# A change to a kernel

A Trainium2 kernel in raw Bass. Each change is traced through the code before it is run; then its result is given, and at the end why.

## The inputs

From the reference program:

~~~python
kernel_name = 'mk_flamingo_gated_d4_seqx_r8_579d6e'
~~~

The reference program's inputs, by name, type and shape:

~~~text
x: float32 [4, 256, 128]
ctx_1024: float32 [4, 64, 128]
mask_Bx1x1xS2_ff0: float32 [4, 1, 1, 64]
mask_SxS_bc0: bool [256, 256]
g_xattn: float32 [4]
g_ffn: float32 [4]
L0_xattn_query_kernel: float32 [16, 128, 64]
L0_xattn_key_kernel: float32 [16, 128, 64]
L0_xattn_value_kernel: float32 [16, 128, 64]
L0_xattn_projection_kernel: float32 [16, 64, 128]
L0_xattn_projection_bias: float32 [128]
L0_ffn_W1: float32 [512, 128]
L0_ffn_b1: float32 [512]
L0_ffn_W2: float32 [128, 512]
L0_ffn_b2: float32 [128]
L0_ffn_scale: float32 []
L1_xattn_WQ: float32 [128, 1024]
L1_xattn_bQ: float32 [1024]
L1_xattn_WK: float32 [128, 1024]
L1_xattn_bK: float32 [1024]
L1_xattn_WV: float32 [128, 1024]
L1_xattn_bV: float32 [1024]
L1_xattn_WO: float32 [1024, 128]
L1_xattn_bO: float32 [128]
L1_ffn_expert_tokens: float32 [8, 128]
L1_ffn_W1: float32 [8, 128, 512]
L1_ffn_b1: float32 [8, 512]
L1_ffn_W2: float32 [8, 512, 512]
L1_ffn_b2: float32 [8, 512]
L1_ffn_W3: float32 [8, 512, 128]
L1_ffn_b3: float32 [8, 128]
L2_xattn_Wq: float32 [128, 128]
L2_xattn_bq: float32 [128]
L2_xattn_Wk: float32 [128, 128]
L2_xattn_bk: float32 [128]
L2_xattn_Wv: float32 [128, 128]
L2_xattn_bv: float32 [128]
L2_ffn_gate_w: float32 [8, 128]
L2_ffn_gate_up_proj: float32 [8, 1024, 128]
L2_ffn_down_proj: float32 [8, 128, 512]
L3_xattn_Wq: float32 [128, 128]
L3_xattn_Wk: float32 [128, 128]
L3_xattn_Wv: float32 [128, 128]
L3_xattn_hist_W: float32 [128, 256]
L3_xattn_hist_b: float32 [256]
L3_xattn_hist_ln_g: float32 [256]
L3_xattn_hist_ln_b: float32 [256]
L3_xattn_ctx_W1: float32 [256, 64]
L3_xattn_ctx_b1: float32 [64]
L3_xattn_ctx_W2: float32 [64, 1]
L3_xattn_ctx_b2: float32 [1]
L3_xattn_kg_W1: float32 [256, 128]
L3_xattn_kg_b1: float32 [128]
L3_xattn_kg_ln_g: float32 [128]
L3_xattn_kg_ln_b: float32 [128]
L3_xattn_kg_W2: float32 [128, 144]
L3_xattn_kg_b2: float32 [144]
L3_xattn_proj_W: float32 [128, 128]
L3_xattn_proj_b: float32 [128]
L3_ffn_router_w: float32 [8, 128]
L3_ffn_gate_w: float32 [8, 128, 256]
L3_ffn_up_w: float32 [8, 128, 256]
L3_ffn_down_w: float32 [8, 256, 128]
~~~

## The kernel

This version passes the check below. Parts that the changes do not touch are left out, as marked.

~~~python
import numpy as np
import concourse.bass as bass
from concourse import mybir
from contextlib import ExitStack, nullcontext
F32 = mybir.dt.float32
BF16 = mybir.dt.bfloat16
I32 = mybir.dt.int32
U32 = mybir.dt.uint32
U8 = mybir.dt.uint8
ALU = mybir.AluOpType
ACT = mybir.ActivationFunctionType
AX = mybir.AxisListType.X
# ... lines 13 to 15 left out
NT = T // P
C = 64
EPS = 1e-5
class Tally:
    def __init__(self, sem):
        self.sem, self.n, self.top, self.mark = sem, 0, None, 0
    def add(self, instruction, by=1):
        instruction.then_inc(self.sem, by)
        self.n += by
        return instruction
# ... lines 26 to 32 left out
    def wait(self, engine):
        engine.wait_ge(self.sem, self.now())
class Together:
    current = None
    def __init__(self, nc):
        self.nc, self.scopes, self.block = nc, [], nc.Block()
    def __enter__(self):
        Together.current = self
        self.opened = self.block.__enter__()
        return self.opened
    def __exit__(self, *error):
        Together.current = None
        self.block.__exit__(*error)
        for scope in reversed(self.scopes):
            scope.free()
class Scope:
    def __init__(self, nc, name):
        self.nc, self.name, self.stack, self.sems = nc, name, ExitStack(), []
    def __enter__(self):
        self.stack.__enter__()
        if Together.current:
            Together.current.scopes.append(self)
        return self
    def __exit__(self, *error):
        if not Together.current:
# ... lines 58 to 76 left out
    def block(self):
        return nullcontext(Together.current.opened) if Together.current else self.nc.Block()
def row(ap):
    return ap.rearrange("(a n) -> a n", a=1)
def setup(nc, a, keep, heads0):
    with Scope(nc, "setup") as s:
        gates_raw = s.sb("gates_raw", [P, 2 * B])
        ctx = s.sb("ctx", [P, 2, D])
        ps = s.psum("ps", [P, 2, 512])
        ctx_loaded, gates_loaded = s.sem("ctx_loaded"), s.sem("gates_loaded")
        zeroed, identity_made, ctx_turned = s.sem("zeroed"), s.sem("identity_made"), s.sem("ctx_turned")
        ctx_kept, gates_made, half_made = s.sem("ctx_kept"), s.sem("gates_made"), s.sem("half_made")
        with s.block() as block:
            @block.sync
            def _(sp):
                sp.dma_start(ctx[:], a["ctx_1024"].rearrange("(u b) k d -> (b k) u d", u=2)).then_inc(ctx_loaded, 16)
                sp.dma_start(gates_raw[:, 0:B], row(a["g_xattn"]).to_broadcast([P, B])).then_inc(gates_loaded, 16)
                sp.dma_start(gates_raw[:, B:2 * B], row(a["g_ffn"]).to_broadcast([P, B])).then_inc(gates_loaded, 16)
                sp.dma_start(keep.x[:], a["x"].rearrange("b (u p) d -> p (b u) d", p=P)).then_inc(keep.x_loaded, 16)
                heads0.load(sp)
            @block.gpsimd
            def _(pool):
                pool.iota(keep.iota[:], pattern=[[1, P]], base=0, channel_multiplier=0,
                          allow_small_or_imprecise_dtypes=True)
                pool.iota(keep.iota_tiles[:], pattern=[[P, NT]], base=0, channel_multiplier=0,
                          allow_small_or_imprecise_dtypes=True)
                pool.iota(keep.token[:], pattern=[[P, NT]], base=0, channel_multiplier=1,
                          allow_small_or_imprecise_dtypes=True)
                pool.memset(keep.identity[:], 0.0).then_inc(zeroed, 1)
                pool.memset(keep.neg_half[:], -0.5).then_inc(half_made, 1)
                pool.wait_ge(zeroed, 1)
                pool.affine_select(out=keep.identity[:], in_=keep.identity[:], compare_op=ALU.not_equal, fill=1.0,
                                   base=0, pattern=[[-1, P]], channel_multiplier=1).then_inc(identity_made, 1)
            @block.scalar
            def _(act):
                act.wait_ge(gates_loaded, 32)
                act.activation(keep.gates[:], gates_raw[:], ACT.Tanh).then_inc(gates_made, 1)
            @block.tensor
            def _(pe):
                pe.wait_ge(ctx_loaded, 16)
                pe.wait_ge(identity_made, 1)
                for u in range(2):
                    pe.transpose(ps[:, u, 0:P], ctx[:, u, :], keep.identity[:]).then_inc(ctx_turned, 1)
            @block.vector
            def _(dve):
                for u in range(2):
                    dve.wait_ge(ctx_turned, u + 1)
                    dve.tensor_copy(keep.ctx_t[:, u * P:(u + 1) * P], ps[:, u, 0:P]).then_inc(ctx_kept, 1)
class RowStats:
    def __init__(self, keep, s):
        self.keep = keep
        self.stats, self.moments = s.sb("stats", [P, NT, 6]), s.sb("moments", [P, NT, 2])
        self.var_eps, self.rstd = s.sb("var_eps", [P, NT]), s.sb("rstd", [P, NT])
        self.stats_made, self.moments_made = s.sem("stats_made"), s.sem("moments_made")
        self.var_ready, self.rstd_ready = s.sem("var_ready"), s.sem("rstd_ready")
# ... lines 132 to 138 stand in the diff
        dve.wait_ge(self.moments_made, NT)
        dve.tensor_scalar(self.var_eps[:], self.moments[:, :, 1], EPS, None, ALU.add).then_inc(self.var_ready, 1)
    def gpsimd(self, pool):
        pool.wait_ge(self.var_ready, 1)
        pool.tensor_tensor(self.rstd[:], self.var_eps[:], self.keep.neg_half[:, 0:NT], ALU.pow)\
            .then_inc(self.rstd_ready, 1)
class HeadWeights:
    def __init__(self, s, weights, biases, out_bias):
        self.weights, self.biases, self.out_bias = weights, biases, out_bias
        self.wq, self.wk, self.wv = (s.sb(n, [P, 16 * C]) for n in ("wq", "wk", "wv"))
        self.wo = s.sb("wo", [P, 8, D])
        self.bias_rows = s.sb("bias_rows", [24, P])
        self.out_bias_rows = s.sb("out_bias_rows", [P, D])
        self.loaded, self.bias_loaded = s.sem("loaded"), s.sem("bias_loaded")
        self.out_bias_loaded, self.wo_loaded = s.sem("out_bias_loaded"), s.sem("wo_loaded")
    def load(self, sp):
        for to, w in zip((self.wq, self.wk, self.wv), self.weights[:3]):
            if len(w.shape) == 3:
                sp.dma_start(to[:].rearrange("i (h o) -> i h o", o=C), w.rearrange("h i o -> i h o"))\
# ... lines 158 to 166 left out
        sp.dma_start(self.out_bias_rows[:], row(self.out_bias).to_broadcast([P, D])).then_inc(self.out_bias_loaded, 16)
def head_operands(nc, keep, name, w, scale, scores_rhs, values_rhs, score_bias, load_ahead=None):
    pairs = 8
    with Scope(nc, name) as s:
        wq, wk, wv, wo, bias_rows, biases = w.wq, w.wk, w.wv, w.wo, w.bias_rows, w.biases
# ... lines 172 to 182 left out
        with s.block() as block:
            @block.sync
            def _(sp):
# ... lines 186 to 188 left out
                if load_ahead:
                    load_ahead(sp)
# ... lines 191 to 194 left out
            def _(pe):
                def project(p):
# ... lines 197 to 201 left out
                    pe.transpose(ps[:, 2 + u, 0:P], wq[:, cols], keep.identity[:]).then_inc(sem["wq_turned"], 1)
# ... lines 203 to 205 left out
                def fold(p):
# ... lines 207 to 213 left out
                    for e in range(2):
                        rows = slice(e * C, (e + 1) * C)
                        mm = pe.matmul(ps[:, 4 + e, 0:256], wq_t[rows, u, :], k_t[rows, u, :], start=True, stop=True)
                        if biases:
                            mm = pe.matmul(ps[:, 4 + e, 256:512], bias[rows, p:p + 1].to_broadcast([C, P]),
                                           k_t[rows, u, :], start=True, stop=True)
# ... lines 220 to 261 left out
            def _(dve):
# ... lines 263 to 266 left out
                def keep_kv(p):
                    u = p % 2
                    dve.wait_ge(sem["kv_made"], p + 1)
                    if p >= 2:
                        dve.wait_ge(sem["scores_made"], 2 * (p - 1))
                    bk = bias[:, pairs + p:pairs + p + 1] if biases else 0.0
                    dve.tensor_scalar(k_t[:, u, :], ps[:, u, 0:256], bk, None, ALU.add).then_inc(sem["k_kept"], 1)
                    if p >= 2:
                        dve.wait_ge(sem["values_made"], p - 1)
                    for e in range(2):
                        rows = slice(e * C, (e + 1) * C)
                        bv = bias[rows, 2 * pairs + p:2 * pairs + p + 1] if biases else 0.0
                        dve.tensor_scalar(v_diag[rows, u, :, e, :],
                                          ps[rows, u, 256:512].rearrange("r (b k) -> r b k", b=B), bv, None, ALU.add)\
                            .then_inc(sem["v_kept"], 1)
                dve.wait_ge(sem["diag_zeroed"], 1)
                keep_kv(0)
                for p in range(pairs):
                    if p + 1 < pairs:
                        keep_kv(p + 1)
                    dve.wait_ge(sem["values_made"], p + 1)
# ... lines 288 to 294 stand in the diff
    with Scope(nc, name) as s:
        moments, rstd = rows.moments, rows.rstd
        xn = s.sb("xn", [P, 2, D])
        xn_t = s.sb("xn_t", [P, 2, P])
        q_t = s.sb("q_t", [P, 2, P]) if query else xn_t
        e = s.sb("e", [P, 2, heads, C])
        probs_t = s.sb("probs_t", [P, 2, pairs, P])
        top = s.sb("top", [P, 2, heads])
        total = s.sb("total", [P, 2, heads])
        inverse = s.sb("inverse", [P, 2, heads])
        change = s.sb("change", [P, 2, D])
        ps_scores = s.psum("ps_scores", [P, 2, heads, C])
        ps_turned = s.psum("ps_turned", [P, 2, 4, P])
        ps_out = s.psum("ps_out", [P, 512])
        ps_xn = s.psum("ps_xn", [P, 512])
        names = ["xn_ready", "xn_turned",
                 "xn_kept", "q_made", "q_kept", "scores_made", "top_found", "biased", "centred", "exp_done", "total_made",
                 "inverse_made", "probs_ready", "probs_turned", "probs_kept", "out_made", "change_made", "x_done"]
        sem = {n: s.sem(n) for n in names}
        with s.block() as block:
            @block.gpsimd
            def _(pool):
                def normalise(t, u):
                    pool.wait_ge(sem["inverse_made"], t + 1)
                    pool.tensor_tensor(e[:, u], e[:, u], inverse[:, u, :, None].to_broadcast([P, heads, C]), ALU.mult)\
                        .then_inc(sem["probs_ready"], 1)
                if not own_columns:
# ... lines 322 to 327 stand in the diff
                    pe.wait_ge(sem["xn_ready"], t + 1)
                    if not first:
                        pe.wait_ge(sem["xn_kept"], t)
                    if query and not first:
                        pe.wait_ge(sem["q_kept"], t)
                    pe.transpose(ps_xn[:, 0:P], xn[:, u, :], keep.identity[:]).then_inc(sem["xn_turned"], 1)
                def queries(t, u):
                    if query:
                        pe.wait_ge(sem["xn_kept"], t + 1)
                        pe.matmul(ps_xn[:, P:2 * P], query[0], xn_t[:, u, :], start=True, stop=True)\
                            .then_inc(sem["q_made"], 1)
                def scores(t, u, b, first=False):
                    pe.wait_ge(sem["q_kept" if query else "xn_kept"], t + 1)
                    if not first:
                        pe.wait_ge(sem["centred"], t - 1)
                    for half in range(2):
                        mm = pe.matmul(ps_scores[:, u, 8 * half:8 * half + 8, :].rearrange("p h k -> p (h k)"),
                                       q_t[:, u, :], scores_rhs[:, b, 512 * half:512 * half + 512],
                                       start=True, stop=True)
                    mm.then_inc(sem["scores_made"], 1)
# ... lines 348 to 388 left out
            def _(act):
# ... lines 390 to 394 left out
                def keep_q(t, u, first=False):
                    if query:
# ... lines 397 to 399 left out
                        act.activation(q_t[:, u, :], ps_xn[:, P:2 * P], ACT.Identity, bias=query[1],
                                       scale=query_scale)\
# ... lines 402 to 433 left out
            def _(dve):
                dve.wait_ge(rows.rstd_ready, 1)
# ... lines 436 to 466 left out
                def update(t, u):
# ... lines 468 to 485 left out
                    dve.scalar_tensor_tensor(out=xt, in0=change[:, u, :], scalar=gate, in1=xt, op0=ALU.mult,
# ... lines 487 to 506 left out
EXPERTS, CHOSEN = 8, 2
TILES = CHOSEN * NT + EXPERTS - 1
SLOTS = TILES * P
class Routes:
    def __init__(self, nc, s, name, before=0):
        self.before, self.gathers_before = before, [16 * before * len(range(u, TILES, 4)) for u in range(4)]
        self.weight = s.sb(f"{name}_weight", [P, CHOSEN, NT])
        self.slot = s.sb(f"{name}_slot", [P, CHOSEN, NT], U32)
# ... lines 515 to 518 left out
def route(nc, keep, name, routes, router, gate, weighted):
    with Scope(nc, name) as s:
# ... lines 521 to 524 left out
        best_at, best_f = s.sb("best_at", [P, NT, 8], U32), s.sb("best_f", [P, CHOSEN, NT])
        chosen, any_chosen = s.sb("chosen", [P, CHOSEN, NT, EXPERTS]), s.sb("any_chosen", [P, NT, EXPERTS])
        before = s.sb("before", [P, P])
# ... lines 528 to 534 left out
        picked, slot_f = s.sb("picked", [P, CHOSEN, NT, EXPERTS]), s.sb("slot_f", [P, CHOSEN, NT])
        slot_i = s.sb("slot_i", [P, 3, CHOSEN * NT], I32)
        place_f = s.sb("place_f", [P, 2, CHOSEN * NT])
        at_row = s.sb("at_row", [P, CHOSEN * NT, P], mybir.dt.float16)
        is_tile = s.sb("is_tile", [P, CHOSEN * NT, TILES])
        at_tile = s.sb("at_tile", [P, CHOSEN * NT, TILES], mybir.dt.float16)
# ... lines 541 to 547 left out
        with s.block() as block:
# ... lines 549 to 556 left out
            def _(pool):
# ... lines 558 to 563 left out
                pool.affine_select(out=before[:], in_=ones[:], compare_op=ALU.is_gt, fill=0.0, base=0,
                                   pattern=[[1, P]], channel_multiplier=-1).then_inc(sem["cut"], 1)
            @block.tensor
            def _(pe):
# ... lines 568 to 581 left out
                pe.matmul(ps[:, 4, 0:NT * EXPERTS], before[:], flat, start=True, stop=True)
# ... lines 583 to 585 left out
                for n in range(CHOSEN * NT):
                    mm = pe.matmul(ps[:, 5, 0:TILES], at_row[:, n, :], at_tile[:, n, :], start=(n == 0),
                                   stop=(n == CHOSEN * NT - 1))
# ... lines 589 to 598 left out
            def _(dve):
# ... lines 600 to 614 left out
                then(dve.tensor_copy(best_f[:], best_at[:, :, 0:CHOSEN].rearrange("p t k -> p k t")))
                for k in range(CHOSEN):
# ... lines 617 to 620 left out
                if weighted:
# ... lines 622 to 624 left out
                    then(dve.tensor_scalar(routes.weight[:, 0, :], gap[:], gate, None, ALU.mult))
                    steps.add(dve.tensor_tensor(routes.weight[:, 1, :], grown[:], routes.weight[:, 0, :], ALU.mult))
                else:
                    steps.add(dve.tensor_scalar(routes.weight[:], keep.neg_half[:, 0:CHOSEN * NT].rearrange(
                        "p (k t) -> p k t", k=CHOSEN), gate, -1.0, ALU.mult, ALU.mult))
# ... lines 630 to 650 left out
                for k in range(CHOSEN):
# ... lines 652 to 660 left out
                n = CHOSEN * NT
# ... lines 662 to 665 left out
                for k in range(CHOSEN):
# ... lines 667 to 681 left out
def pairs_of_tiles(engine, first, last, step):
    pairs = (last - first + 1) // 2
    with engine.Fori(0, pairs) as i:
# ... lines 685 to 688 left out
def expert_index(engine, routes, j):
    return engine.value_load(routes.expert_of[0:1, bass.ds(j, 1)], min_val=0, max_val=EXPERTS - 1)
# ... lines 691 to 1014 left out
                        j = 1 + 2 * i + u
                        keep_slots(j + 2, 1 - u)
                        multiply(j + 1, u)
                        keep_result(j - 1, u, i, first)
                steady(0, True)
                with dve.Fori(1, (TILES - 3) // 2) as i:
                    steady(i, False)
                j = TILES - 2
                multiply(j + 1, 0)
                keep_result(j - 1, 0, (j - 1) // 2)
                keep_result(j, 1, j // 2)
                keep_result(j + 1, 0, (j + 1) // 2)
class Combine:
    def __init__(self, keep, s, routes, out=None):
        self.keep, self.routes, self.out = keep, routes, out
        self.mine = s.sb("mine", [P, CHOSEN, NT, D])
        self.added, self.stored = s.sem("added"), s.sem("stored")
    def gather(self, pool):
        for t in range(NT):
            for k in range(CHOSEN):
                pool.indirect_dma_start(self.mine[:, k, t, :], None, self.routes.results,
                                        bass.IndirectOffsetOnAxis(ap=self.routes.slot[:, k, t:t + 1], axis=0))\
                    .then_inc(self.keep.got[CHOSEN * t + k], 16)
# ... lines 1038 to 1045 stand in the diff
                for k in range(CHOSEN):
                    dve.wait_ge(self.keep.got[CHOSEN * t + k], 16 * (routes.before + 1))
                    if k:
                        dve.wait_ge(self.added, CHOSEN * t + k)
# ... lines 1050 to 1055 stand in the diff
                for b in range(B):
                    sp.wait_ge(self.added, 2 * CHOSEN * (b + 1))
                    sp.dma_start(self.out[b].rearrange("(u p) d -> p u d", p=P), x[:, 2 * b:2 * b + 2, :])\
                        .then_inc(self.stored, 16)
                sp.wait_ge(self.stored, 16 * B)
def turn_gated_weights(nc, a, keep, name, gate_up, down, w_in, w_out):
    width = down.shape[2]
    jobs = []
    for e in range(EXPERTS):
        for n in range(2 * width // 512):
            jobs.append((gate_up[:, e, 4 * n:4 * n + 4, :], w_in[:, e, 512 * n:512 * n + 512]))
        jobs.append((down[:, e, :].rearrange("o (c k) -> o c k", k=P), w_out[:, e, :, :].rearrange("k c o -> k (c o)")))
    with Scope(nc, name) as s:
        ps = s.psum("ps", [P, 2, 512])
        turned, kept = s.sem("turned"), s.sem("kept")
        with s.block() as block:
            @block.tensor
            def _(pe):
                for e, n in enumerate(keep.raw_loaded):
                    pe.wait_ge(n, 16)
# ... lines 1076 to 1087 left out
class ConvWeights:
# ... lines 1089 to 1097 left out
    def load(self, a, sp):
        def rows_of(v, rows, n):
            return row(a[v]).to_broadcast([rows, n])
# ... lines 1101 to 1113 left out
def conv_kernels(nc, keep, name, w, taps, gather):
    heads, wide, inner = 16, 2 * D, 64
    with Scope(nc, name) as s:
# ... lines 1117 to 1119 left out
        stats, moments, rstd = s.sb("stats", [P, 2, 6]), s.sb("moments", [P, 2, 2]), s.sb("rstd", [P, 2, 1])
# ... lines 1121 to 1136 left out
        with s.block() as block:
            @block.gpsimd
            def _(pool):
# ... lines 1140 to 1148 left out
                gather(pool)
# ... lines 1150 to 1214 left out
            def _(dve):
# ... lines 1216 to 1222 left out
                for u in range(2):
                    steps.add(dve.bn_stats(stats[:, u, :], eh[:, u, :]))
                steps.wait(dve)
                for u in range(2):
                    steps.add(dve.bn_aggr(moments[:, u, :], stats[:, u, :]))
# ... lines 1228 to 1260 left out
                then(dve.bn_stats(kp_stats[:], kp[:]))
# ... lines 1262 to 1285 left out
def conv_attention_any_mask(nc, a, keep, name, taps, gate):
    heads, wide = 16, 8
    scale = float(wide) ** -0.5
    with Scope(nc, name) as s:
        ps = s.psum("ps", [P, 8, 512])
        norm = Normed(s, keep, ps[:, 0], ps[:, 1])
        wq, wk, wv, proj = (s.sb(n, [P, D]) for n in ("wq", "wk", "wv", "proj"))
# ... lines 1293 to 1309 left out
        with s.block() as block:
            @block.sync
            def _(sp):
                with sp.If(keep.mask_is_odd(sp) > 0):
                    for to, w in zip((wq, wk, wv, proj), ("Wq", "Wk", "Wv", "proj_W")):
# ... lines 1315 to 1342 left out
            def _(pe):
                with pe.If(keep.mask_is_odd(pe) > 0):
# ... lines 1345 to 1349 left out
                    with pe.Fori(0, B) as b:
                        xt = norm.xt[:, bass.ds(2 * b, 2), :].rearrange("p t k -> p (t k)")
                        pe.wait_ge(sem["x_done"], b + 1)
                        pe.matmul(ps[:, 2, 0:S], wq[:], xt, start=True, stop=True)
# ... lines 1354 to 1411 left out
            def _(dve):
                with dve.If(keep.mask_is_odd(dve) > 0):
# ... lines 1414 to 1425 left out
                    with dve.Fori(0, B) as b:
# ... lines 1427 to 1481 left out
                        dve.scalar_tensor_tensor(out=xb, in0=change[:], scalar=gate, in1=xb, op0=ALU.mult, op1=ALU.add)\
                            .then_inc(sem["x_done"], 1)
def check_mask(nc, a, keep, name):
    with Scope(nc, name) as s:
        mask_u8, given, causal = s.sb("mask_u8", [P, 2, S], U8), s.sb("given", [P, 2, S]), s.sb("causal", [P, 2, S])
        ones, off = s.sb("ones", [P, 1]), s.sb("off", [P, 1])
        ps = s.psum("ps", [1, 1])
        names = ["loaded", "ones_set", "causal_set", "causal_made", "steps", "off_ready", "off_counted", "flagged"]
        sem = {n: s.sem(n) for n in names}
        with s.block() as block:
            @block.sync
            def _(sp):
                sp.dma_start(mask_u8[:], a["mask_SxS_bc0"].rearrange("(u i) j -> i u j", i=P)).then_inc(sem["loaded"], 16)
            @block.gpsimd
            def _(pool):
                pool.memset(ones[:], 1.0).then_inc(sem["ones_set"], 1)
                pool.memset(causal[:], 1.0).then_inc(sem["causal_set"], 1)
                pool.wait_ge(sem["causal_set"], 1)
                pool.affine_select(out=causal[:], in_=causal[:], compare_op=ALU.is_ge, fill=0.0, base=-1,
                                   pattern=[[-P, 2], [1, S]], channel_multiplier=-1).then_inc(sem["causal_made"], 1)
            @block.tensor
            def _(pe):
                pe.wait_ge(sem["ones_set"], 1)
                pe.wait_ge(sem["off_ready"], 1)
                pe.matmul(ps[:], off[:], ones[:], start=True, stop=True).then_inc(sem["off_counted"], 1)
            @block.vector
            def _(dve):
                steps = Tally(sem["steps"])
                dve.wait_ge(sem["loaded"], 16)
                steps.add(dve.tensor_copy(given[:], mask_u8[:]))
                steps.wait(dve)
                dve.wait_ge(sem["causal_made"], 1)
                steps.add(dve.tensor_tensor(given[:], given[:], causal[:], ALU.not_equal))
                steps.wait(dve)
                dve.tensor_reduce(off[:], given[:].rearrange("p u j -> p (u j)"), AX, ALU.max)\
                    .then_inc(sem["off_ready"], 1)
                dve.wait_ge(sem["off_counted"], 1)
                dve.tensor_scalar(keep.odd_mask[:], ps[:], 1.0, None, ALU.min).then_inc(sem["flagged"], 1)
                dve.wait_ge(sem["flagged"], 1)
def conv_attention_causal(nc, a, keep, name, taps, gate):
# ... lines 1522 to 1527 left out
    with Scope(nc, name) as s:
# ... lines 1529 to 1531 left out
        wq, wk, wv, proj, bias = (s.sb(n, [P, D]) for n in ("wq", "wk", "wv", "proj", "bias"))
# ... lines 1533 to 1560 left out
        jobs = ([("keys", 0, g, "dve_read") for g in range(G)] + [("queries", 0, g, "act_read") for g in range(G)]
                + [("q_f", half, 0, "act_read") for half in range(2)] + [("k_f", half, 0, "dve_read") for half in range(2)]
                + [("v", half, before, "act_read") for before in range(2) for half in range(2)]
# ... lines 1564 to 1574 left out
        def spread_keys(engine, steps, ready, b):
            if b >= 2:
                engine.wait_ge(sem["scores_made"], G * 3 * (b - 1))
            if b >= 2:
                engine.wait_ge(ready, G * (b - 1))
            for c in range(3):
                tap = row_taps[:, b * G:(b + 1) * G, c:c + 1].to_broadcast([rows3, G, S])
                to = one_shift if c else keys_summed
                steps.add(engine.tensor_tensor(to[:], keys[:, :, b, c:c + S], tap, ALU.mult))
                steps.wait(engine)
                if c:
                    steps.add(engine.tensor_tensor(keys_summed[:], keys_summed[:], one_shift[:], ALU.add))
                    steps.wait(engine)
            for g in range(G):
                engine.tensor_tensor(keys_apart[:, b % 2, g], keys_summed[:, g:g + 1].to_broadcast([rows3, R, S]),
# ... lines 1590 to 1592 left out
        with s.block() as block:
            @block.sync
            def _(sp):
                with sp.If(keep.mask_is_odd(sp) < 1):
                    for to, w in zip((wq, wk, wv, proj), ("Wq", "Wk", "Wv", "proj_W")):
# ... lines 1598 to 1601 left out
            def _(pool):
                with pool.If(keep.mask_is_odd(pool) < 1):
# ... lines 1604 to 1651 left out
                    def near_values(b, t):
# ... lines 1653 to 1659 left out
                        for below_by, rows in enumerate((v, v_before)):
                            near_steps.add(pool.tensor_tensor(
                                near_v[:, n % 4, below_by], rows[:, n],
# ... lines 1663 to 1697 left out
            def _(pe):
                with pe.If(keep.mask_is_odd(pe) < 1):
# ... lines 1700 to 1704 left out
                    for n, (what, half, which, _) in enumerate(jobs):
# ... lines 1706 to 1713 left out
                        elif what in ("q_f", "k_f"):
                            mm = pe.matmul(bank(n), (wq if what == "q_f" else wk)[:], of_batches, start=True, stop=True)
# ... lines 1716 to 1802 left out
            def _(act):
                with act.If(keep.mask_is_odd(act) < 1):
# ... lines 1805 to 1824 left out
                    def misc(use):
# ... lines 1826 to 1835 left out
                        else:
                            act.activation(change[:, 2 * b:2 * b + 2].rearrange("p t k -> p (t k)"), ps[:, 6, 0:2 * D],
                                           ACT.Copy, scale=gate).then_inc(sem["misc_read"], 1)
# ... lines 1839 to 1871 left out
            def _(dve):
                with dve.If(keep.mask_is_odd(dve) < 1):
                    norm.vector(dve)
                    dve.wait_ge(sem["loaded"], 80)
                    for n, w in enumerate((wq, wk)):
# ... lines 1877 to 1956 left out
                    def gather(n):
# ... lines 1958 to 1980 left out
                    for n in range(len(units)):
                        if n + 1 < len(units):
                            centre(n + 1)
                        if n == 0:
                            dve.wait_ge(norm.xn_ready, NT)
                            dve.scalar_tensor_tensor(out=keep.x[:], in0=bias[:, None, :].to_broadcast([P, NT, D]),
                                                     scalar=gate, in1=keep.x[:], op0=ALU.mult, op1=ALU.add)\
                                .then_inc(sem["biased_x"], 1)
                        gather(n)
# ... lines 1990 to 1992 left out
                            normalise(n)
                        if n % 3 == 1 and n // 3 + 2 < B:
                            products_of(n // 3 + 2)
                    normalise(len(units) - 1)
class Keep:
    def __init__(self, nc, s):
        self.x = s.sb("x", [P, NT, D])
        self.ctx_t = s.sb("ctx_t", [P, B * C])
        self.identity = s.sb("identity", [P, P])
        self.gates = s.sb("gates", [P, 2 * B])
        self.neg_half = s.sb("neg_half", [P, 16])
        self.iota = s.sb("iota", [P, P])
        self.iota_tiles = s.sb("iota_tiles", [P, NT])
        self.token = s.sb("token", [P, NT])
        self.odd_mask = s.sb("odd_mask", [1, 1], I32)
        self.x_loaded = s.sem("x_loaded")
        self.routes = [Routes(nc, s, f"ffn{n + 1}", n) for n in range(3)]
        self.gathered = [s.gpsimd_dma_sem(f"gathered{u}") for u in range(4)]
        self.got = [s.gpsimd_dma_sem(f"got{k}{t}") for t in range(NT) for k in range(CHOSEN)]
# ... lines 2012 to 2018 stand in the diff
        wk, wv = s.sb("wk", [P, D]), s.sb("wv", [P, D])
        ctx_twice = s.sb("ctx_twice", [P, B, 2, C])
        bias_k, head_mask, k_t = s.sb("bias_k", [P, 1]), s.sb("head_mask", [P, heads]), s.sb("k_t", [P, B * C])
        ps = s.psum("ps", [P, 2, 512])
        names = ["weights_loaded", "bias_loaded", "mask_loaded", "ones_set", "lower_cut", "mask_made", "k_made",
                 "k_kept", "v_made", "rhs_zeroed", "v_kept", "k_spread", "ones_placed", "q_scaled", "ctx_doubled",
                 "out_bias_loaded"]
        sem = {n: s.sem(n) for n in names}
        with s.block() as block:
            @block.sync
            def _(sp):
                sp.dma_start(wk[:], a["L2_xattn_Wk"]).then_inc(sem["weights_loaded"], 16)
                sp.dma_start(wv[:], a["L2_xattn_Wv"]).then_inc(sem["weights_loaded"], 16)
                sp.dma_start(wq[:], a["L2_xattn_Wq"]).then_inc(sem["weights_loaded"], 16)
                sp.dma_start(score_bias[:].rearrange("p b k -> p (b k)"),
                             a["mask_Bx1x1xS2_ff0"].rearrange("b x y k -> (x y) (b k)").to_broadcast([P, B * C]))\
                    .then_inc(sem["mask_loaded"], 16)
                sp.wait_ge(sem["mask_loaded"], 16)
                for to, v in ((bias_k, "L2_xattn_bk"), (bias_q, "L2_xattn_bq")):
                    sp.dma_start(to[:], a[v].rearrange("(p c) -> p c", c=1)).then_inc(sem["bias_loaded"], 16)
                sp.dma_start(out_bias_rows[:], row(a["L2_xattn_bv"]).to_broadcast([P, D]))\
# ... lines 2040 to 2046 stand in the diff
                pool.memset(values_rhs[:], 0.0).then_inc(sem["rhs_zeroed"], 1)
                pool.wait_ge(sem["ones_set"], 1)
                pool.affine_select(out=head_mask[:], in_=head_mask[:], compare_op=ALU.is_ge, fill=0.0, base=0,
                                   pattern=[[-wide, heads]], channel_multiplier=1).then_inc(sem["lower_cut"], 1)
                pool.wait_ge(sem["lower_cut"], 1)
                pool.affine_select(out=head_mask[:], in_=head_mask[:], compare_op=ALU.is_ge, fill=0.0, base=wide - 1,
                                   pattern=[[wide, heads]], channel_multiplier=-1).then_inc(sem["mask_made"], 1)
                pool.wait_ge(sem["rhs_zeroed"], 1)
                pool.wait_ge(sem["mask_made"], 1)
                for e in range(2):
                    if e:
                        pool.wait_ge(sem["ones_placed"], e)
                    pool.memset(values_rhs[e * C:(e + 1) * C, :, :, 2 * wide + e:2 * wide + e + 1], 1.0)\
                        .then_inc(sem["ones_placed"], 1)
                pool.wait_ge(sem["ones_placed"], 2)
                gather(pool)
            @block.tensor
            def _(pe):
                pe.wait_ge(sem["weights_loaded"], 48)
# ... lines 2066 to 2072 left out
            def _(act):
                act.wait_ge(sem["bias_loaded"], 32)
                act.activation(bias_q[:], bias_q[:], ACT.Copy, scale=scale).then_inc(sem["q_scaled"], 1)
                act.wait_ge(sem["v_made"], 1)
                act.wait_ge(sem["rhs_zeroed"], 1)
                for e in range(2):
                    rows = slice(e * C, (e + 1) * C)
                    act.activation(values_rhs[rows, :, :, e * wide:(e + 1) * wide],
                                   ps[rows, 1, :].rearrange("r (b p e d) -> r b p e d", b=B, e=2, d=wide)[:, :, :, e, :],
# ... lines 2082 to 2096 left out
class Normed:
    def __init__(self, s, keep, bank_a, bank_b, padded=False):
        self.keep, self.banks, self.padded = keep, (bank_a, bank_b), padded
        self.xn, self.xt = s.sb("xn", [P, NT, D]), s.sb("xt", [P, B, S + 2] if padded else [P, NT, P])
        self.stats, self.moments = s.sb("stats", [P, NT, 6]), s.sb("moments", [P, NT, 2])
        self.var_eps, self.rstd = s.sb("var_eps", [P, NT]), s.sb("rstd", [P, NT])
        self.stats_made, self.moments_made = s.sem("stats_made"), s.sem("moments_made")
        self.var_ready, self.rstd_ready = s.sem("var_ready"), s.sem("rstd_ready")
        self.xn_ready, self.xn_turned, self.xt_ready = s.sem("xn_ready"), s.sem("xn_turned"), s.sem("xt_ready")
    def vector(self, dve):
        x = self.keep.x
        for t in range(NT):
            dve.bn_stats(self.stats[:, t, :], x[:, t, :]).then_inc(self.stats_made, 1)
        for t in range(NT):
            dve.wait_ge(self.stats_made, t + 1)
            dve.bn_aggr(self.moments[:, t, :], self.stats[:, t, :]).then_inc(self.moments_made, 1)
        dve.wait_ge(self.moments_made, NT)
        dve.tensor_scalar(self.var_eps[:], self.moments[:, :, 1], EPS, None, ALU.add).then_inc(self.var_ready, 1)
        dve.wait_ge(self.rstd_ready, 1)
        for t in range(NT):
            dve.tensor_scalar(self.xn[:, t, :], x[:, t, :], self.moments[:, t, 0:1], self.rstd[:, t:t + 1],
                              ALU.subtract, ALU.mult).then_inc(self.xn_ready, 1)
    def gpsimd(self, pool):
        pool.wait_ge(self.var_ready, 1)
        pool.tensor_tensor(self.rstd[:], self.var_eps[:], self.keep.neg_half[:, 0:NT], ALU.pow)\
            .then_inc(self.rstd_ready, 1)
# ... lines 2123 to 2138 left out
def lora_ffn(nc, a, keep, name, gate):
    with Scope(nc, name) as s:
# ... lines 2141 to 2151 left out
        with s.block() as block:
# ... lines 2153 to 2222 left out
            def _(dve):
# ... lines 2224 to 2248 left out
                def update(b):
# ... lines 2250 to 2253 left out
                    dve.scalar_tensor_tensor(out=keep.x[:, 2 * b:2 * b + 2, :], in0=change[:, b % 2], scalar=gate,
# ... lines 2255 to 2281 left out
            def _(pe):
                pe.wait_ge(w.loaded, 96)
                pe.transpose(ps[:, 0:64], w.b_rows[:], keep.identity[0:64, 0:64]).then_inc(turned, 1)
            @block.vector
            def _(dve):
                dve.wait_ge(turned, 1)
                dve.tensor_copy(w.b[:], ps[:, 0:64]).then_inc(kept, 1)
def program(nc, a, out):
    with Scope(nc, "keep") as s:
        keep = Keep(nc, s)
        def gate(kind, layer):
            return keep.gates[:, B * kind + layer:B * kind + layer + 1]
        with Scope(nc, "experts1") as own:
            w = GeluWeights(own)
            with Scope(nc, "heads1") as early:
                heads1 = HeadWeights(early, [a[f"L1_xattn_{n}"] for n in ("WQ", "WK", "WV", "WO")],
                                     [a[f"L1_xattn_{n}"] for n in ("bQ", "bK", "bV")], a["L1_xattn_bO"])
                def load_layer1(sp):
                    heads1.load(sp)
                    load_gelu_weights(a, w, sp)
                with Scope(nc, "attention0") as q:
                    heads0 = HeadWeights(q, [a[f"L0_xattn_{n}_kernel"] for n in ("query", "key", "value", "projection")],
                                         None, a["L0_xattn_projection_bias"])
                    setup(nc, a, keep, heads0)
                    scores_rhs, values_rhs = q.sb("scores_rhs", [P, B, 16 * C]), q.sb("values_rhs", [P, B, 8, D])
                    rows = RowStats(keep, q)
                    with Together(nc) as block:
                        block.vector(rows.vector)
                        head_operands(nc, keep, "operands0", heads0, 0.125, scores_rhs, values_rhs, None, load_layer1)
                        block.gpsimd(rows.gpsimd)
                    cross_attention(nc, a, keep, "core0", scores_rhs, values_rhs, None, heads0.out_bias_rows, gate(0, 0),
                                    rows)
                lora_ffn(nc, a, keep, "ffn0", gate(1, 0))
                with Scope(nc, "attention1") as q:
                    scores_rhs, values_rhs = q.sb("scores_rhs", [P, B, 16 * C]), q.sb("values_rhs", [P, B, 8, D])
                    score_bias = q.sb("score_bias", [P, B, 16 * C])
                    rows = RowStats(keep, q)
                    with Together(nc) as block:
                        block.vector(rows.vector)
                        head_operands(nc, keep, "operands1", heads1, 0.125, scores_rhs, values_rhs, score_bias)
                        block.gpsimd(rows.gpsimd)
                    cross_attention(nc, a, keep, "core1", scores_rhs, values_rhs, score_bias, heads1.out_bias_rows,
                                    gate(0, 1), rows)
            turn_expert_biases(nc, keep, "biases1", w)
            route(nc, keep, "route1", keep.routes[0], a["L1_ffn_expert_tokens"], gate(1, 1), False)
            gelu_experts(nc, keep, "experts1", keep.routes[0], w.w1, w.w2, w.w3, w.b[:, 0:32], w.b[:, 32:64], w.b3)
        with Scope(nc, "experts23") as own:
# ... lines 2329 to 2331 left out
            with Scope(nc, "kernels") as conv:
                conv_weights = ConvWeights(conv)
                with Scope(nc, "experts2") as experts2:
                    w_in2, w_out2 = experts2.sb("w_in2", [P, EXPERTS, 1024]), experts2.sb("w_out2", [P, EXPERTS, 4, D])
                    with Scope(nc, "raw2") as raw:
                        gate_up, down = raw.sb("gate_up", [P, EXPERTS, 8, D]), raw.sb("down", [P, EXPERTS, 512])
                        keep.raw_loaded = [raw.sem("gate_up_loaded"), raw.sem("down_loaded")]
                        def load_layers23(sp):
                            sp.dma_start(gate_up[:], a["L2_ffn_gate_up_proj"].rearrange("e (c i) h -> i e c h", i=P))\
                                .then_inc(keep.raw_loaded[0], 16)
                            sp.dma_start(down[:], a["L2_ffn_down_proj"].rearrange("e h i -> h e i"))\
                                .then_inc(keep.raw_loaded[1], 16)
                            conv_weights.load(a, sp)
                            for n, v in enumerate(("gate", "up")):
                                sp.dma_start(w_in3[:, :, 256 * n:256 * (n + 1)], a[f"L3_ffn_{v}_w"].rearrange("e d i -> d e i"))\
                                    .then_inc(loaded3, 16)
                            sp.dma_start(w_out3[:], a["L3_ffn_down_w"].rearrange("e (c i) d -> i e c d", i=P))\
                                .then_inc(loaded3, 16)
                        with Scope(nc, "attention2") as q:
                            scores_rhs, values_rhs = q.sb("scores_rhs", [P, B, 16 * C]), q.sb("values_rhs", [P, B, 8, 18])
                            score_bias, wq = q.sb("score_bias", [P, B, C]), q.sb("wq", [P, D])
                            bias_q, out_bias = q.sb("bias_q", [P, 1]), q.sb("out_bias", [P, D])
# ... lines 2354 to 2373 stand in the diff
                    gated_experts(nc, keep, "gated2", keep.routes[1], w_in2, w_out2)
                with Together(nc) as block, Scope(nc, "combine2") as c:
                    combine = Combine(keep, c, keep.routes[1])
                    conv_kernels(nc, keep, "kernels3", conv_weights, taps, combine.gather)
                    combine.add(block)
            conv_attention_any_mask(nc, a, keep, "masked3", taps, gate(0, 3))
            conv_attention_causal(nc, a, keep, "causal3", taps, gate(0, 3))
            with nc.Block() as block:
                @block.tensor
                def _(pe):
                    pe.wait_ge(loaded3, 48)
            route(nc, keep, "route3", keep.routes[2], a["L3_ffn_router_w"], gate(1, 3), True)
            gated_experts(nc, keep, "gated3", keep.routes[2], w_in3, w_out3)
        with Together(nc) as block, Scope(nc, "combine3") as c:
            combine = Combine(keep, c, keep.routes[2], out)
            block.gpsimd(combine.gather)
            combine.add(block)
def kernel(**inputs):
    import concourse.bacc as bacc
    from concourse.bass_utils import run_bass_kernel_spmd
# ... lines 2394 to 2404 left out
~~~

## The check

Each version is built for the chip and then run in the instruction-level simulator with its race detector on. The run must end, and the outputs must be finite and agree with the reference within bounds. A version can fail by a data race, a semaphore race, a deadlock, NaN or inf, wrong values, a read of memory that it has not written, or a refusal by the build. The simulator fills memory that was never written with NaN and refuses most reads of bytes that still belong to an earlier tile.

## Change 1, to the kernel above

~~~diff
--- before.py
+++ after.py
@@ -132,7 +132,11 @@
     def vector(self, dve):
         dve.wait_ge(self.keep.x_loaded, 16)
         for t in range(NT):
-            dve.bn_stats(self.stats[:, t, :], self.keep.x[:, t, :]).then_inc(self.stats_made, 1)
+            self.stats_of_tile(dve, t)
+        self.join_stats(dve)
+    def stats_of_tile(self, dve, t):
+        dve.bn_stats(self.stats[:, t, :], self.keep.x[:, t, :]).then_inc(self.stats_made, 1)
+    def join_stats(self, dve):
         for t in range(NT):
             dve.wait_ge(self.stats_made, t + 1)
             dve.bn_aggr(self.moments[:, t, :], self.stats[:, t, :]).then_inc(self.moments_made, 1)
@@ -288,7 +292,7 @@
                     dve.tensor_copy(values_rhs[:, :, p, :], ps[:, 6 + p % 2, :].rearrange("r (b n) -> r b n", b=B))\
                         .then_inc(sem["values_kept"], 1)
 def cross_attention(nc, a, keep, name, scores_rhs, values_rhs, score_bias, out_bias_rows, gate, rows, query=None,
-                    query_scale=1.0):
+                    query_scale=1.0, load_ahead=None):
     heads, pairs = 16, 8
     width = values_rhs.shape[3]
     own_columns = width < D
@@ -322,6 +326,8 @@
                     with pool.Fori(0, NT // 2) as i:
                         for u in range(2):
                             normalise(2 * i + u, u)
+            if load_ahead:
+                block.sync(load_ahead)
             @block.tensor
             def _(pe):
                 def turn_xn(t, u, first=False):
@@ -1038,8 +1044,11 @@
     def wait_gathered(self, engine):
         for got in self.keep.got:
             engine.wait_ge(got, 16 * (self.routes.before + 1))
-    def add(self, block):
+    def add(self, block, rows=None):
         x, routes = self.keep.x, self.routes
+        def stats(dve, t):
+            dve.wait_ge(self.added, CHOSEN * (t + 1))
+            rows.stats_of_tile(dve, t)
         @block.vector
         def _(dve):
             for t in range(NT):
@@ -1050,6 +1059,13 @@
                     dve.scalar_tensor_tensor(out=x[:, t, :], in0=self.mine[:, k, t, :],
                                              scalar=routes.weight[:, k, t:t + 1], in1=x[:, t, :],
                                              op0=ALU.mult, op1=ALU.add).then_inc(self.added, 1)
+                if rows and t:
+                    stats(dve, t - 1)
+            if rows:
+                stats(dve, NT - 1)
+                rows.join_stats(dve)
+        if rows:
+            block.gpsimd(rows.gpsimd)
         if self.out is not None:
             @block.sync
             def _(sp):
@@ -2012,7 +2028,7 @@
     def mask_is_odd(self, engine):
         return engine.value_load(self.odd_mask[0:1, 0:1], min_val=0, max_val=1)
 def latent_operands(nc, a, keep, name, scores_rhs, values_rhs, score_bias, wq, bias_q, scale, out_bias_rows,
-                    gather, load_ahead):
+                    gather):
     heads = 16
     wide = D // heads
     with Scope(nc, name) as s:
@@ -2040,7 +2056,6 @@
                     .then_inc(sem["out_bias_loaded"], 16)
                 sp.wait_ge(sem["out_bias_loaded"], 16)
                 sp.wait_ge(sem["weights_loaded"], 48)
-                load_ahead(sp)
             @block.gpsimd
             def _(pool):
                 pool.memset(head_mask[:], 1.0).then_inc(sem["ones_set"], 1)
@@ -2354,20 +2369,11 @@
                             rows = RowStats(keep, q)
                             with Together(nc) as block, Scope(nc, "combine1") as c:
                                 combine = Combine(keep, c, keep.routes[0])
-                                def load_then(sp):
-                                    combine.wait_gathered(sp)
-                                    load_layers23(sp)
-                                check_mask(nc, a, keep, "mask")
                                 latent_operands(nc, a, keep, "operands2", scores_rhs, values_rhs, score_bias, wq, bias_q,
-                                                8 ** -0.5, out_bias, combine.gather, load_then)
-                                def rows_of_sum(dve):
-                                    dve.wait_ge(combine.added, CHOSEN * NT)
-                                    rows.vector(dve)
-                                combine.add(block)
-                                block.vector(rows_of_sum)
-                                block.gpsimd(rows.gpsimd)
+                                                8 ** -0.5, out_bias, combine.gather)
+                                combine.add(block, rows)
                             cross_attention(nc, a, keep, "core2", scores_rhs, values_rhs, score_bias, out_bias,
-                                            gate(0, 2), rows, (wq[:], bias_q[:]), 8 ** -0.5)
+                                            gate(0, 2), rows, (wq[:], bias_q[:]), 8 ** -0.5, load_layers23)
                         with Together(nc):
                             turn_gated_weights(nc, a, keep, "weights2", gate_up, down, w_in2, w_out2)
                             route(nc, keep, "route2", keep.routes[1], a["L2_ffn_gate_w"], gate(1, 2), True)
~~~

### Trace

1. The diff, hunk by hunk.
- Hunk 1: `RowStats.vector` is split into `stats_of_tile` and `join_stats`; touches `stats`, `moments`, `stats_made`, `moments_made`.
- Hunk 2: `cross_attention` gains `load_ahead=None`.
- Hunk 3: `block.sync(load_ahead)` in the core block; a new SP program there.
- Hunk 4: `Combine.add` gains `rows` and a helper `stats` that waits on `added`.
- Hunk 5: `stats(dve, t - 1)` inside the add loop, then `stats(dve, NT - 1)`, `join_stats`, `block.gpsimd(rows.gpsimd)`; touches `keep.x`, `added`, `var_ready`, `rstd_ready`.
- Hunks 6 and 7: `latent_operands` loses `load_ahead` and its call.
- Hunk 8: removes `load_then`, `rows_of_sum` and `check_mask(nc, a, keep, "mask")`; passes `load_layers23` to core2; touches `gate_up`, `down`, the conv weights, `w_in3`, `w_out3`, `raw_loaded`, `loaded3`, `keep.odd_mask`.

2. Constants. The definitions of B, T and S are left out. `w_in3`'s neighbours give nothing, but `ctx` is loaded as `(u b) k d -> (b k) u d` with u=2 and C=64 into 128 partitions, so b=2 and B=4. The store `x[:, 2 * b:2 * b + 2, :]` gives two tiles a batch, NT=8. CHOSEN=2, so `added` ends at 16.

3. Hunk 1. For attention0 and attention1 `vector` still issues the wait on `x_loaded`, eight `bn_stats`, then eight waits with `bn_aggr`, then the `var_eps` step, which now belongs to `join_stats` because the printed lines after 138 follow its loop. The instruction sequence is the same as before.

4. Hunks 4 and 5, the loop by hand. Does each `bn_stats` read a finished tile of x?
- t=0: add k=0 (added→1); k=1 waits `added >= 1`, adds (→2). No stats, since t is 0.
- t=1: k=0 (→3); k=1 waits `added >= 3` (→4). `stats(dve, 0)` waits `added >= 2`, reads `x[:, 0]`, whose writers are increments 1 and 2.
- t=4: →9, →10; `stats(dve, 3)` waits `added >= 8`, the second add of tile 3.
- t=7: →15, →16; `stats(dve, 6)` waits 14; after the loop `stats(dve, 7)` waits 16.
All increments of `added` come from VectorE, whose queue the Trainium skill (PSUM — Partial Sum Buffer) states to be strict FIFO, and each is attached to the writing instruction. The value 2(t+1) is thus reached by tile t's second add. `dve.wait_ge(self.added, CHOSEN * (t + 1))` closes the read-after-write.

5. Neighbours on VectorE. `bn_stats` of tile t−1 sits between the second add of tile t and the first add of tile t+1. It reads `x[:, t-1]` and writes `stats[:, t-1]`; the neighbours write `x[:, t]` and `x[:, t+1]`. The bytes are disjoint. It increments `stats_made`, not `added`, so the waits `CHOSEN * t + k` keep their values. `stats_made` climbs 1 to 8 in tile order, and `join_stats` waits t+1 before each `bn_aggr`.

6. Waits dropped with `rows_of_sum`: `added >= 16`, now the wait of the last `stats` call, and `x_loaded >= 16`, which attention0's `rows.vector` already passed on this engine. `rows.gpsimd` is still placed after the Pool program of `latent_operands` that ends in `gather(pool)`. It waits `var_ready`, which depends on the adds, which depend on `got`, issued earlier on Pool. No cycle forms. With `rows=None` combine2 and combine3 emit what they did before.

7. The moved loads. They went out after `combine.wait_gathered(sp)` in the combine1 block; now they go out at the start of the core2 block. Their destinations were allocated in `raw2`, `kernels` and `experts23`, all open around core2, so core2's own tiles lie elsewhere, and no printed core2 line reads them. Are the readers ordered? `turn_gated_weights` has `pe.wait_ge(n, 16)` for both `keep.raw_loaded`, and `pe.wait_ge(loaded3, 48)` matches three DMAs of 16. The waits of `conv_kernels` on the conv weights are left out. The dropped `wait_gathered` ordered the loads behind the gathers; VectorE waits on every `got` in the earlier block. Whether `cross_attention` already holds an SP program in its unprinted lines is not visible. No fault shows in the printed lines here.

8. The removed `check_mask` call. What goes with it: the load of `mask_u8`, the building of `causal`, the matmul into its PSUM tile, eight semaphores private to its scope, and one write that outlives the scope: `dve.tensor_scalar(keep.odd_mask[:], ps[:], 1.0, None, ALU.min)`. No outside engine waits on those semaphores, so no deadlock arises from their loss.

9. Who else writes `odd_mask`? `Keep` only allocates it: `self.odd_mask = s.sb("odd_mask", [1, 1], I32)`. `setup` is printed whole and writes `x`, `iota`, `iota_tiles`, `token`, `identity`, `neg_half`, `gates`, `ctx_t`, but not `odd_mask`. Is `check_mask` called again? `program` is printed apart from lines 2329 to 2331, three lines at the head of `experts23` before any block, and the part in the diff. The diff adds no call anywhere; after `turn_gated_weights` and `route` come `gated_experts`, `conv_kernels`, `combine.add`, then the two conv attentions. The only printed writer is now never emitted.

10. The first read. `conv_attention_any_mask(nc, a, keep, "masked3", ...)` opens with `with sp.If(keep.mask_is_odd(sp) > 0):`, and likewise on PE and DVE. `mask_is_odd` is `engine.value_load(self.odd_mask[0:1, 0:1], min_val=0, max_val=1)`. It loads four bytes of SBUF that no instruction of this version has written. The tile lives in the outermost scope, allocated at the start, so it holds the simulator's NaN fill. The read is unconditional on every engine that branches, and on every schedule.

11. How it shows. The read is into a register as int32, so the NaN pattern does not appear as a float NaN in a tensor. The check lists a read of unwritten memory as a failure in itself. Should the load go through, the pattern lies outside the bounds 0 to 1. How the builder treats such a value the Trainium skill does not say. All engines would load the same bits and take the same branch: a positive value selects the any-mask path, which is a complete layer for any mask, and a negative one the causal path. That leaves a small opening for correct output.

12. Space. The removed scope frees SBUF, one PSUM tile and semaphores; nothing is added, so the build has no new cause to refuse.

13. Weighing. The interleaved statistics are closed by the wait in step 4, and the moved loads by `raw_loaded` and `loaded3`. A race from the dropped `wait_gathered` would come earlier in the run, but no printed line supports it. The certain fault is the `value_load` of `keep.odd_mask` in masked3, with its writer gone. The run is expected to build, pass layers 0 to 2 and stop there on a read of unwritten memory.

Verdict before the run: it reads memory that it has not written, or goes out of bounds (chance of passing: 7 in 100).

### Result

The version read memory that it had not written, or went out of bounds.

~~~text
RuntimeError: Attempt to read data for sbuf tensor keep_odd_mask (id: 14) accessed memory that's uninitialized
~~~

## Trying a fix

Steps 8 to 10 already found this fault: the message's `keep_odd_mask` is the tile that `mask_is_odd` loads, and hunk 8 removed its only writer with the call of `check_mask`. A repair can emit that call before `masked3`; the `combine1` block held it before without clashing.

~~~diff
--- before.py
+++ after.py
@@ -2370,4 +2370,5 @@
                             with Together(nc) as block, Scope(nc, "combine1") as c:
                                 combine = Combine(keep, c, keep.routes[0])
+                                check_mask(nc, a, keep, "mask")
                                 latent_operands(nc, a, keep, "operands2", scores_rhs, values_rhs, score_bias, wq, bias_q,
                                                 8 ** -0.5, out_bias, combine.gather)
~~~

VectorE again writes `odd_mask` and waits on `flagged` before the block ends, so every later `value_load` finds written bytes. The tiles, PSUM and semaphores of that block return to those of the passing kernel. The interleaved statistics and the loads moved into `core2` stay; both come before the first error, so the risk is a race behind it, at the readers of `w_in3` and `w_out3`, but `pe.wait_ge(loaded3, 48)` makes it unlikely. Chance of passing: 88 in 100.

The patched version passed the check.

The run confirms that restoring the call clears the refused read and that no further fault shows in the simulator; the patched version was not run on a chip. The patch cures the fault, because the flag is computed again. It gives up one part of the change, the mask check's removal from the `combine1` block. The interleaved statistics and the moved loads passed only together; no run tested either alone.

## Why change 1 failed

The deciding rule comes from the check: a `value_load` of SBUF bytes that nothing has written stops the run. Before the change the call in the `combine1` block, which ends ahead of `masked3`, protected the load.

The code settles that a chip is exposed too (not run): the flag would be leftover SBUF bytes. Taken as read, a value below 1 selects the causal path with the mask never compared, wrong for a mask that is not causal.

The trace in hindsight. Steps 8 to 10 decided it, and they hold.

Step 2 inferred B=4 and NT=8, since the definitions are left out. The printed shapes agree: 128/64 = 2 batches per u, and two u give 4. Steps 7 and 9 rested partly on left-out lines. Step 13 says too much where it closes the moved loads by `raw_loaded` and `loaded3`: `load_layers23` also calls `conv_weights.load(a, sp)`, and the waits for those weights are left out, as step 7 noted.

The message bears out step 9: no unprinted line had written the flag before the refused read. It also settles step 11, since the load did not go through. The race weighed in step 13 was not reported; the patched version, in which no printed line calls `wait_gathered`, passes in the simulator.

To carry over. When a change deletes or moves a call, list every tile the callee writes that outlives its scope, including flags read later by `value_load`, and confirm that a writer is still emitted and ordered before the first read.
